# A change to a kernel

A Trainium2 kernel in raw Bass. Each change is traced through the code before it is run; then its result is given, and at the end why.

## The inputs

From the reference program:

~~~python
kernel_name = 'mk_gnn_resnorm_d2_gnn_r8_3ecc0a'
~~~

The reference program's inputs, by name, type and shape:

~~~text
x: float32 [6250, 128]
src: int32 [206250]
dst: int32 [206250]
edge_attr_128: float32 [206250, 128]
edge_attr_16: float32 [206250, 16]
edge_weight1: float32 [206250, 1]
L0_gnn_W_lin: float32 [128, 128]
L0_gnn_W_edge: float32 [128, 16]
L0_gnn_att_src: float32 [1, 4, 32]
L0_gnn_att_dst: float32 [1, 4, 32]
L0_gnn_att_edge: float32 [1, 4, 32]
L0_gnn_bias: float32 [128]
L0_gnn_ln_gamma: float32 [128]
L0_gnn_ln_beta: float32 [128]
L1_gnn_Wq: float32 [128, 128]
L1_gnn_Wk: float32 [128, 128]
L1_gnn_Wv: float32 [128, 128]
~~~

## The kernel

This version passes the check below. Parts that the changes do not touch are left out, as marked.

~~~python
import numpy as np
import concourse.bass as bass
from concourse import mybir
F32 = mybir.dt.float32
BF16 = mybir.dt.bfloat16
I32 = mybir.dt.int32
ALU = mybir.AluOpType
ACT = mybir.ActivationFunctionType
AX = mybir.AxisListType
P = 128
NODES, FEAT = 6250, 128
EDGES = 206250
HEADS0, HEADS1 = 4, 8
EDGE_DIM = 16
GROUP = 8
CHUNK_GROUPS = 12
CHUNK_TILES = GROUP * CHUNK_GROUPS
RUNS = P // HEADS0
RUN = CHUNK_TILES * P // RUNS
RUN_TILES = RUN // P
TILES = -(-EDGES // P)
CHUNKS = -(-TILES // CHUNK_TILES)
TILES0 = CHUNKS * CHUNK_TILES
GROUPS0 = TILES0 // GROUP
GROUPS1 = -(-TILES // GROUP)
LAST_TILES = TILES - (CHUNKS - 1) * CHUNK_TILES
LAST_GROUPS = -(-LAST_TILES // GROUP)
NODE_BLOCKS = -(-(NODES + P) // P)
NODE_ROWS = NODE_BLOCKS * P
MROW = FEAT + HEADS0
XROW = MROW + HEADS0
PARTS = 3
WIN = 42
KWIN = PARTS * WIN
# ... lines 35 to 40 left out
RING_COLS = 2 * CHUNK_TILES * XROW
# ... lines 42 to 45 left out
assert FIN_NODES == 1 << 9 and KWIN <= P and PASS_MUL * WIN >= 1 << PASS_SHIFT and GROUP * EDGE_DIM == P and CHUNKS % 2 == 1 and BATCHES % 2 == 0
assert RUN_TILES * RUNS == CHUNK_TILES and LAST_GROUPS % 2 == 0
# ... lines 48 to 51 left out
def window_starts(eng, regs, base_row, first_group, pass_no):
    eng.reg_load(regs, base_row[0:1, bass.DynSlice(first_group, len(regs))])
    out = []
    for reg in regs:
        eng.reg_add(reg, reg, pass_no * WIN)
        eng.reg_alu(reg, reg, NODES, op=ALU.min)
        out.append(eng.snap(reg, min_val=0, max_val=NODES))
    return out
def rows_start(eng, reg, fin_row, slot, pass_no):
    eng.reg_load(reg, fin_row[0:1, bass.DynSlice(slot, 1)])
    eng.reg_add(reg, reg, pass_no * FIN_NODES)
    eng.reg_alu(reg, reg, NODE_ROWS - FIN_NODES, op=ALU.min)
    return eng.snap(reg, min_val=0, max_val=NODE_ROWS - FIN_NODES)
# ... lines 65 to 67 left out
def program(nc, xT, xpad, src_idx0, src_tile, dst_tile, dst_row, dst_runs, base_rep, last_rep, base_row,
            ea_turned, ea, ew, w_linT, w_lin, att, w_edge, att_edge, wqkvT, rows, fin_row, ident, neg_ident, iota, node_of, own_tile, sel, sel_heads, fold,
            out):
    S = nc.alloc_semaphore
# ... lines 72 to 74 left out
    ai_table = nc.dram_tensor("ai_table", [NODE_ROWS, PARTS, HEADS0], BF16, kind="Internal").ap()
    q_table = nc.dram_tensor("q_table", [NODE_ROWS, PARTS, FEAT], BF16, kind="Internal").ap()
    x1_table = nc.dram_tensor("x1_table", [NODE_ROWS, FEAT], F32, kind="Internal").ap()
    kv_table = nc.dram_tensor("kv_table", [NODE_ROWS, 2 * FEAT], F32, kind="Internal").ap()
    ident_sb = sb("ident_sb", [P, P])
    iota_sb = sb("iota_sb", [P, WIN])
# ... lines 81 to 84 left out
    base_sb = sb("base_sb", [1, GROUPS0], I32)
    passes_sb = sb("passes_sb", [P, 1], I32)
    fin_sb = sb("fin_sb", [1, CHUNKS], I32)
    rows_sb = sb("rows_sb", [P, 3 * FEAT])
    w_sb = sb("w_sb", [P, 3 * FEAT])
# ... lines 90 to 93 left out
    idx1 = den_cols[:, 0:GROUPS1 * GROUP].bitcast(I32)
    we_att = sb("we_att", [P, GROUP * HEADS0])
# ... lines 96 to 99 left out
    x1_rows = ring[:, RING_COLS - NODE_ROWS:]
    work = sb("work", [P, 5 * GROUP * P])
    dst_all = [sb(f"dst_all{i}", [P, GROUP * P], I32) for i in range(2)]
    idx0 = [sb(f"idx{i}", [P, CHUNK_TILES], I32) for i in range(2)]
    idx0_in = [S(f"idx_in{i}") for i in range(2)]
    psum = nc.alloc_psum_tensor("psum", [P, 8 * 512], F32).ap()
# ... lines 106 to 117 left out
    w_lin_sb = ring[:, at + 16:at + 16 + FEAT]
# ... lines 119 to 122 left out
    W0 = FEAT + 2 * HEADS0
# ... lines 124 to 152 left out
    with nc.Block() as block:
        @block.sync
        def _(sp):
            for to, of in ((w_lin_sb, w_lin), (att_sb, att), (rhs0[:, 0:FEAT], w_linT), (w_edge_sb, w_edge),
# ... lines 157 to 162 left out
            with sp.Fori(0, PIECES) as i:
                sp.wait_ge(rows_copied, PIECE_PAIRS * (i + 2))
                sp.dma_start(x_table[bass.DynSlice(i * PIECE_NODES, PIECE_NODES), :].rearrange("(b p) w -> p b w", p=P),
                             table_rows[:, bass.DynSlice(i * 2 * PIECE_PAIRS, 2 * PIECE_PAIRS), :]).then_inc(rows_out, 16)
            sp.wait_ge(ai_split, 1)
            sp.dma_start(ai_table.rearrange("(b p) s h -> p b (s h)", p=P), ai_parts.rearrange("p b s h -> p b (s h)"))\
# ... lines 169 to 172 left out
        def _(pool):
            for to, of in ((dst_i, dst_tile), (base_i, base_rep), (last_i, last_rep), (base_sb, base_row), (fin_sb, fin_row)):
# ... lines 175 to 178 left out
            pool.memset(table_rows[:, :, FEAT:MROW], 1.0).then_inc(ones_set, 1)
            pool.dma_start(idx0[0], src_idx0[0, :, :]).then_inc(idx0_in[0], 16)
# ... lines 181 to 183 left out
        def _(pe):
# ... lines 185 to 188 left out
            def piece(i):
                for j in range(PIECE_PAIRS):
                    pe.wait_ge(rows_copied, PIECE_PAIRS * i + j + 1)
                    pe.wait_ge(ai_made, PIECE_PAIRS * i + j + 1)
                    for b in range(2):
                        last = pe.matmul(pair_ps[j][:, b * W0:(b + 1) * W0],
                                         xT_sb[:, i * PIECE_NODES + (2 * j + b) * P:][:, 0:P], rhs0, start=True, stop=True)
                    last.then_inc(rows_made, 1)
# ... lines 197 to 201 left out
        def _(act):
            act.sem_inc(rows_copied, PIECE_PAIRS)
            for i in range(PIECES):
                for j in range(PIECE_PAIRS):
# ... lines 206 to 208 left out
                    act.activation(pair[:, :, 0:FEAT], made[:, :, 0:FEAT], ACT.Copy)
                    act.activation(pair[:, :, MROW:XROW], made[:, :, FEAT:FEAT + HEADS0], ACT.Copy).then_inc(rows_copied, 1)
        @block.vector
        def _(dve):
# ... lines 213 to 216 left out
            dve.tensor_copy(rhs0[:, FEAT:W0], bank[0][:, 0:2 * HEADS0]).then_inc(folded_sb, 1)
            dve.tensor_tensor(out=we_att.rearrange("p (t h) -> p t h", h=HEADS0),
                              in0=bank[1][:, 0:HEADS0].unsqueeze(1).to_broadcast([P, GROUP, HEADS0]),
                              in1=own_tile_sb.rearrange("p (t h) -> p t h", h=HEADS0), op=ALU.mult)
            with dve.Fori(0, PIECES) as i:
                for j in range(PIECE_PAIRS):
                    dve.wait_ge(rows_copied, PIECE_PAIRS * (i + 1) + j + 1)
                    dve.tensor_copy(ai_all[:, bass.DynSlice((i * PIECE_PAIRS + j) * 2 * HEADS0, 2 * HEADS0)]
                                    .rearrange("p (b h) -> p b h", b=2),
                                    pair_ps[j].rearrange("p (b w) -> p b w", b=2)[:, :, FEAT + HEADS0:W0]).then_inc(ai_made, 1)
# ... lines 227 to 229 left out
            for part in range(1, PARTS):
# ... lines 231 to 235 left out
                last = dve.tensor_copy(ai_parts[:, :, part, :], per_block(ai_rest if part == 1 else ai_all))
            last.then_inc(ai_split, 1)
# ... lines 238 to 241 left out
            dve.tensor_tensor(out=drel.rearrange("p (g t) -> p g t", t=GROUP),
                              in0=dst_i.rearrange("p (g t) -> p g t", t=GROUP),
                              in1=base_i.unsqueeze(2).to_broadcast([P, GROUPS0, GROUP]), op=ALU.subtract)
# ... lines 245 to 255 left out
            dve.tensor_copy(fin_i[:, 1:CHUNKS],
                            base_i.rearrange("p (s g) -> p s g", g=CHUNK_GROUPS)[:, 1:CHUNKS, 0])
# ... lines 258 to 267 left out
    shared = dict(
        x_table=x_table, ai_table=ai_table, q_table=q_table, kv_table=kv_table, xpad=xpad,
        src_idx0=src_idx0, src_tile=src_tile, dst_row=dst_row, dst_runs=dst_runs, ea_turned=ea_turned,
        ea=ea, ew=ew, x1_table=x1_table, fin_sb=fin_sb, rows_sb=rows_sb, w_sb=w_sb, neg_ident_bf=neg_ident_bf, out=out, ident_sb=ident_sb, iota_sb=iota_sb,
        node_col=node_col, node_pass=node_pass, sel_sb=sel_sb, sel_heads_sb=sel_heads_sb, fold_sb=fold_sb,
        drel=drel, base_f=base_f, base_sb=base_sb, passes_sb=passes_sb, sumT=sumT, denT=denT,
        we_att=we_att, ring=ring, idx0=idx0, idx0_in=idx0_in, idx1=idx1, x1_rows=x1_rows, work=work, dst_all=dst_all, psum=psum, bank=bank, wide=wide)
# ... lines 275 to 277 left out
def layer0(nc, S, sb, shared):
    k = shared
    GP = GROUP * P
# ... lines 281 to 284 left out
    onehot = [part(GROUP * WIN).rearrange("p (t n) -> p t n", t=GROUP) for _ in range(2)]
    message = [part(GROUP * MROW).rearrange("p (t f) -> p t f", t=GROUP) for _ in range(2)]
    sum_rows = [part(MROW)[0:WIN, :] for _ in range(2)]
    onehotT = [part(GP // 2).bitcast(BF16)[0:KWIN, :] for _ in range(2)]
    ROWS = CHUNK_GROUPS * HEADS0
    dst_scores = part(GP)[0:ROWS, :]
    assert cut[0] <= 5 * GP
# ... lines 292 to 296 left out
    x_less, x1s, x1T = (again(FIN_NODES) for _ in range(3))
    kv_rows = again(2 * FIN_NODES)
    q_rows = again(PARTS * FIN_NODES // 2).bitcast(BF16).rearrange("p (b s f) -> p b s f", b=FIN, s=PARTS)
    assert used[0] <= cut[0] - GP
# ... lines 301 to 327 left out
    dst_all = k["dst_all"]
    ea_pair = [sb(f"ea_pair{i}", [P, 2, P]) for i in range(2)]
    idx = k["idx0"]
    runs_dst = sb("runs_dst", [P, RUN + 2], I32)
    ai_win = sb("ai_win", [KWIN, CHUNK_GROUPS * ROWS], BF16)
    zeros = sb("zeros", [1, 512], BF16)
    score = sb("score", [P, HEADS0, CHUNK_TILES])
    iota_pass = k["bank"][3][:, 0:WIN]
    ex_ps = k["bank"][3][:, P:P + HEADS0 * CHUNK_TILES].rearrange("p (h t) -> p h t", h=HEADS0)
# ... lines 337 to 341 left out
    assert used[0] + 5 * P <= cut[0] - GP
    carry = sb("carry", [1, HEADS0])
    x_rows = k["ring"][:, 0:2 * CHUNK_TILES * XROW].rearrange("p (t w) -> p t w", w=XROW)
    scores_ps = k["bank"][0][:, 0:CHUNK_TILES * HEADS0]
    dst_ps = k["wide"][0][0:ROWS, :]
    dst_turned = k["bank"][1][:, 0:GROUP * ROWS]
    runs_ps = k["bank"][1][:, 0:RUN]
    small_ps = k["bank"][2]
    rows_ps = [k["wide"][1][0:WIN, u * 512:u * 512 + MROW] for u in range(2)]
    sum_ps = [k["bank"][1 + u][:, 0:WIN] for u in range(2)]
    den_ps = [k["bank"][1 + u][0:HEADS0, P:P + WIN] for u in range(2)]
    idx_in = k["idx0_in"]
# ... lines 354 to 356 left out
    ea_in = [S(f"ea_in{i}") for i in range(2)]
    ea_used = S("ea_used")
    ai_in = [S(f"ai_in{i}") for i in range(2)]
    dst_in = [S(f"dst_in{i}") for i in range(2)]
    dst_used = S("dst_used")
    onehotT_made = S("onehotT_made")
    scores_added = S("scores_added")
    runs_in = S("runs_in")
    runs_used = S("runs_used")
    msg_made = S("msg_made")
# ... lines 367 to 373 left out
    zeros_set = S("zeros_set")
# ... lines 375 to 383 left out
    HALF = CHUNK_GROUPS // 2
    STEPS = 5
    run_ends = [ahead[:, RUN - 1:RUN], cols[:, 0:1], cols[:, 1:2]]
    with nc.Block() as block:
        @block.sync
        def _(sp):
            passes = sp.value_load(k["passes_sb"][0:1, 0:1], min_val=1, max_val=MAX_PASSES)
            visit = counter(sp, "sp_visit0")
            regs = [sp.alloc_register(f"sp_base0{u}") for u in range(2)]
            fin_visit = counter(sp, "sp_fin_visit")
            fin_reg = sp.alloc_register("sp_fin")
            def finish(s):
                with sp.Fori(0, passes) as r:
                    v = sp.snap(fin_visit)
                    start = rows_start(sp, fin_reg, k["fin_sb"], s, r)
                    sp.wait_ge(x_fin_used, v + 1)
                    sp.dma_start(blocks(x_fin), k["xpad"][bass.DynSlice(start, FIN_NODES), :]
                                 .rearrange("(b p) f -> p b f", p=P)).then_inc(x_fin_in, 16)
                    sp.reg_add(fin_visit, fin_visit, 1)
            def chunk(s):
# ... lines 404 to 429 stand in the diff
                finish(s - 1)
            finish(CHUNKS - 1)
        @block.gpsimd
        def _(pool):
            ALL = 16 * CHUNK_TILES
            def chunk(h, nth, s, tiles, before, following):
                wait_here(pool, idx_in[h], 16 * (nth + 1), pool_gate)
                wait_here(pool, rows_released, s + 1, pool_gate)
                for t in range(tiles):
                    pool.indirect_dma_start(x_rows[:, h * CHUNK_TILES + t, :], None, k["x_table"],
                                            bass.IndirectOffsetOnAxis(idx[h][:, t:t + 1], 0))\
                        .then_inc(gathered[h], 16)
                    if t == 4:
                        if before is not None:
                            pool.wait_ge(gathered[1 - h], before)
                            pool.sem_inc(chunk_ready, 1)
# ... lines 446 to 451 stand in the diff
                chunk(1, i, 2 * i + 1, CHUNK_TILES, ALL * (i + 1), 2 * i + 2)
                chunk(0, i + 1, 2 * i + 2, CHUNK_TILES, ALL * (i + 1), 2 * i + 3)
            chunk(1, PAIRS, CHUNKS - 2, CHUNK_TILES, ALL * (PAIRS + 1), CHUNKS - 1)
# ... lines 455 to 476 stand in the diff
                for half in range(2):
                    last = pe.matmul(dst_ps[:, half * 512:(half + 1) * 512], ai_win[:, g * ROWS:(g + 1) * ROWS],
                                     onehotT[g % 2][:, half * 512:(half + 1) * 512], start=False, stop=False)
                last.then_inc(scores_added, 1)
            def close_scores(s):
                for half in range(2):
                    last = pe.matmul(dst_ps[:, half * 512:(half + 1) * 512], zeros[:, 0:ROWS], zeros, start=False, stop=True)
                last.then_inc(scores_summed, 1)
                wait_here(pe, dst_copied, s + 1, pe_gate)
                for t in range(GROUP):
                    last = pe.transpose(dst_turned[:, t * ROWS:(t + 1) * ROWS], dst_scores[:, t * P:(t + 1) * P],
                                        k["ident_sb"][0:ROWS, 0:ROWS])
                last.then_inc(dst_score_turned, 1)
            def maxima(s):
                pe.wait_ge(dve_to_pe, STEPS * s + 1)
                for t in range(RUN_TILES):
                    last = pe.transpose(runs_ps[:, t * P:(t + 1) * P],
                                        score.rearrange("p h (c t) -> p (h c) t", t=RUN_TILES)[:, :, t], k["ident_sb"])
                last.then_inc(pe_to_dve, 1)
                pe.wait_ge(dve_to_pe, STEPS * s + 2)
                for c in range(3):
                    last = pe.transpose(small_ps[0:1, c * P:(c + 1) * P], run_ends[c], k["ident_sb"])
                last.then_inc(pe_to_dve, 1)
# ... lines 500 to 511 left out
            def sums_group(c, g):
                u = g % 2
                pe.wait_ge(msg_made, c + g + 1)
                for t in range(GROUP):
                    last = pe.matmul(rows_ps[u], onehot[u][:, t, :], message[u][:, t, :], start=t == 0, stop=t == GROUP - 1)
                last.then_inc(rows_summed, 1)
            def turn_sums(c, g):
                u = g % 2
                wait_here(pe, sum_rows_copied, c + g + 1, pe_gate)
                ident = k["ident_sb"][0:WIN, 0:WIN]
                pe.transpose(sum_ps[u], sum_rows[u][:, 0:FEAT], ident)
                pe.transpose(den_ps[u], sum_rows[u][:, FEAT:MROW], ident).then_inc(summed, 1)
            def finish(s):
                with pe.Fori(0, passes) as r:
                    v = pe.snap(fin_visit)
# ... lines 527 to 529 left out
                    for b in range(FIN):
                        last = pe.matmul(dn_ps[:, b * HEADS0:(b + 1) * HEADS0], dT[:, b * P:(b + 1) * P],
                                         k["fold_sb"], start=True, stop=True)
                    last.then_inc(fin_turned, 1)
                    wait_here(pe, x1_made, v + 1, pe_gate)
                    for b in range(FIN):
                        last = pe.transpose(y_ps[:, b * P:(b + 1) * P], x1s[:, b * P:(b + 1) * P], k["ident_sb"])
                    last.then_inc(x1_turned, 1)
                    wait_here(pe, x1T_copied, v + 1, pe_gate)
                    def query(parts):
                        for b in range(FIN):
                            to = q_ps[parts % 2][:, b * P:(b + 1) * P]
                            last = pe.matmul(to, x1T[:, b * P:(b + 1) * P], k["w_sb"][:, 0:FEAT], start=True, stop=parts == 0)
                            for part in range(parts):
                                last = pe.matmul(to, k["neg_ident_bf"], q_rows[:, b, part, :], start=False, stop=part == parts - 1)
                        last.then_inc(q_made, 1)
                    query(0)
                    for b in range(FIN):
                        last = pe.matmul(kv_ps[b // 2][:, b % 2 * 2 * FEAT:(b % 2 + 1) * 2 * FEAT], x1T[:, b * P:(b + 1) * P],
                                         k["w_sb"][:, FEAT:], start=True, stop=True)
                        if b % 2 == 1:
                            last.then_inc(kv_made, 1)
                    for part in range(1, PARTS):
                        wait_here(pe, q_part_copied, 2 * v + part, pe_gate)
# ... lines 554 to 573 stand in the diff
                    pe.reg_add(d_visit, d_visit, 1)
                wait_here(pe, sums_added, pe.snap(c_visit), pe_gate)
                close_scores(s + 1)
                finish(s)
            maxima(CHUNKS - 1)
            with pe.Fori(0, passes) as r:
# ... lines 580 to 588 stand in the diff
        def _(act):
            def copy_dst_scores(s):
                act.wait_ge(scores_summed, s + 1)
                act.activation(dst_scores, dst_ps, ACT.Copy).then_inc(dst_copied, 1)
            def exponentials(s):
                act.wait_ge(shifted, s + 1)
                act.activation(ahead, back, ACT.Exp)
                act.activation(cols[:, 5:6], cols[:, 4:5], ACT.Exp).then_inc(exp_done, 1)
                act.wait_ge(exT_done, s + 1)
                turned = runs_ps.rearrange("p (t q) -> p q t", t=RUN_TILES)
                act.activation(ex_ps.rearrange("p h (c t) -> p (h c) t", t=RUN_TILES), turned, ACT.Copy).then_inc(ex_copied, 1)
            def copy_sums(groups):
                with act.Fori(0, passes) as r:
                    c = act.snap(c_visit)
                    for g in range(groups):
# ... lines 604 to 606 left out
                    act.reg_add(c_visit, c_visit, groups)
# ... lines 608 to 611 left out
            def finish(s):
                with act.Fori(0, passes) as r:
                    v = act.snap(fin_visit)
                    start = rows_start(act, fin_reg, k["fin_sb"], s, r)
                    rows_of = lambda table: table[bass.DynSlice(start, FIN_NODES), :].rearrange("(b p) f -> p b f", p=P)
                    act.wait_ge(sums_added, act.snap(c_visit))
                    act.activation(sT, k["sumT"][:, bass.DynSlice(start, FIN_NODES)], ACT.Copy)
                    act.activation(dT, k["denT"][:, bass.DynSlice(start, FIN_NODES)], ACT.Copy).then_inc(sums_copied, 1)
# ... lines 620 to 624 left out
                    for b in range(FIN):
                        last = act.activation(x1s[:, b * FEAT:(b + 1) * FEAT], x1s[:, b * FEAT:(b + 1) * FEAT], ACT.Identity,
                                              bias=shift[:, b:b + 1], scale=rstd[1][:, b:b + 1])
                    last.then_inc(x1_made, 1)
                    act.wait_ge(x1_turned, v + 1)
                    act.activation(x1T, y_ps, ACT.Copy).then_inc(x1T_copied, 1)
                    act.dma_start(rows_of(k["x1_table"]), blocks(x1s)).then_inc(fin_out, 16)
# ... lines 632 to 644 left out
                    act.dma_start(k["q_table"][bass.DynSlice(start, FIN_NODES), :, :].rearrange("(b p) s f -> p b (s f)", p=P),
# ... lines 646 to 648 left out
                    act.reg_add(fin_visit, fin_visit, 1)
            copy_dst_scores(0)
            with act.Fori(0, CHUNKS - 1) as s:
                exponentials(s)
                copy_sums(CHUNK_GROUPS)
# ... lines 654 to 656 left out
            copy_sums(LAST_GROUPS)
            finish(CHUNKS - 1)
        @block.vector
        def _(dve):
# ... lines 661 to 664 left out
            regs = [dve.alloc_register(f"dve_base0{u}") for u in range(2)]
            before = dve.alloc_register("dve_base_before0")
            dve.memset(zeros, 0.0)
            dve.memset(ai_win, 0.0).then_inc(zeros_set, 1)
# ... lines 669 to 671 left out
            for credit, n in ((rows_released, 2), (ea_used, 2), (dst_used, 2), (scores_added, 2), (runs_used, 1),
# ... lines 673 to 679 left out
            def next_pass():
                dve.drain()
                for numbers in (k["node_pass"], iota_pass):
                    dve.tensor_scalar(numbers, numbers, float(WIN), None, ALU.add)
                dve.drain()
            def scores_onehot(u, v, group):
                dve.wait_ge(dst_in[u], 16 * (v + 1))
                dve.wait_ge(scores_added, 2 * v + u + 1)
                dve.tensor_scalar(onehotT[u], dst_all[u][0:KWIN, :], k["base_f"][0:KWIN, bass.DynSlice(group, 1)],
                                  k["node_pass"][0:KWIN, :], ALU.subtract, ALU.is_equal).then_inc(onehotT_made, 1)
                dve.drain().then_inc(dst_used, 1)
            def scores_so_far(s):
# ... lines 692 to 700 left out
                dve.tensor_copy(score.rearrange("p h (g t) -> p h g t", t=GROUP),
                                dst_turned.rearrange("p (t g h) -> p h g t", g=CHUNK_GROUPS, h=HEADS0))
                dve.drain()
                dve.tensor_tensor(out=score.rearrange("p h t -> p t h"), in0=score.rearrange("p h t -> p t h"),
                                  in1=scores_ps.rearrange("p (t h) -> p t h", h=HEADS0), op=ALU.add)
                dve.drain()
            def maxima(s):
                dve.wait_ge(chunk_ready, s + 1)
                dve.tensor_tensor(out=score.rearrange("p h t -> p t h"), in0=score.rearrange("p h t -> p t h"),
                                  in1=x_rows[:, bass.DynSlice((s % 2) * CHUNK_TILES, CHUNK_TILES), MROW:XROW],
# ... lines 711 to 759 left out
                dve.reg_load(regs[0], k["base_sb"][0:1, bass.DynSlice(s * CHUNK_GROUPS, 1)])
                first = dve.snap(regs[0], min_val=0, max_val=NODES)
                dve.wait_ge(exT_done, s + 1)
                column = k["sumT"][:, bass.DynSlice(first, 1)]
                dve.tensor_tensor(out=column, in0=column, in1=small_ps[:, 404:405], op=ALU.mult)
                column = k["denT"][:, bass.DynSlice(first, 1)]
                dve.tensor_tensor(out=column, in0=column, in1=small_ps[0:HEADS0, 406:407], op=ALU.mult)
                wait_here(dve, ex_copied, s + 1, dve_gate)
            def make(u, s, tile):
                dve.tensor_tensor(out=onehot[u], in0=iota_pass.unsqueeze(1).to_broadcast([P, GROUP, WIN]),
                                  in1=k["drel"][:, bass.DynSlice(s * CHUNK_TILES + tile, GROUP)].unsqueeze(2)
                                  .to_broadcast([P, GROUP, WIN]), op=ALU.is_equal)
                dve.tensor_tensor(
                    out=message[u].rearrange("p t (f h) -> p t f h", h=HEADS0),
                    in0=x_rows[:, bass.DynSlice((s % 2) * CHUNK_TILES + tile, GROUP), 0:MROW]
                    .rearrange("p t (f h) -> p t f h", h=HEADS0),
                    in1=ex_ps[:, :, bass.DynSlice(tile, GROUP)].rearrange("p h t -> p t h").unsqueeze(2)
                    .to_broadcast([P, GROUP, MROW // HEADS0, HEADS0]),
                    op=ALU.mult).then_inc(msg_made, 1)
            def add(u, start, group):
                dve.wait_ge(summed, group + 3)
                for sums, part in ((k["sumT"], sum_ps[u]), (k["denT"], den_ps[u])):
                    window = sums[:, bass.DynSlice(start, WIN)]
                    last = dve.tensor_tensor(out=window, in0=window, in1=part, op=ALU.add)
                last.then_inc(sums_added, 1)
            def finish(s):
                y, z, e = blocks(y_ps), blocks(z_ps), blocks(e_ps)
                bias, gamma, beta = (k["rows_sb"][:, i * FEAT:(i + 1) * FEAT].unsqueeze(1).to_broadcast([P, FIN, FEAT])
                                     for i in range(3))
                with dve.Fori(0, passes) as r:
                    v = dve.snap(fin_visit)
# ... lines 791 to 795 left out
                    dve.tensor_tensor(out=z.rearrange("p b (h d) -> p b h d", h=HEADS0),
                                      in0=y.rearrange("p b (d h) -> p b h d", h=HEADS0),
                                      in1=rden.rearrange("p (b h) -> p b h", h=HEADS0).unsqueeze(3)
                                      .to_broadcast([P, FIN, HEADS0, FEAT // HEADS0]), op=ALU.mult)
# ... lines 800 to 825 left out
                    dve.reg_add(fin_visit, fin_visit, 1)
            def messages(s, groups, more):
                wait_here(dve, fin_written, dve.snap(fin_visit) + 1, dve_gate)
                first_pass()
                with dve.Fori(0, passes) as r:
                    def pair(g, first):
                        v = dve.snap(c_visit)
                        d = dve.snap(d_visit)
                        tile = 2 * g * GROUP
                        make(0, s, tile)
                        if more:
                            scores_onehot(0, d, (s + 1) * CHUNK_GROUPS + 2 * g)
                        else:
                            dve.drain()
                        if not first:
                            add(1, dve.snap(before, min_val=0, max_val=NODES), 2 * v - 1)
                        make(1, s, tile + GROUP)
                        if more:
                            scores_onehot(1, d, (s + 1) * CHUNK_GROUPS + 2 * g + 1)
                        else:
                            dve.drain()
                        starts = window_starts(dve, regs, k["base_sb"], s * CHUNK_GROUPS + 2 * g, r)
                        dve.reg_mov(before, starts[1])
                        add(0, starts[0], 2 * v)
                        dve.reg_add(c_visit, c_visit, 1)
                        if more:
                            dve.reg_add(d_visit, d_visit, 1)
                    pair(0, True)
                    with dve.Fori(1, groups // 2) as g:
                        pair(g, False)
                    dve.drain()
                    add(1, dve.snap(before, min_val=0, max_val=NODES), 2 * dve.snap(c_visit) - 1)
# ... lines 858 to 860 left out
            with dve.Fori(0, passes) as r:
                with dve.Fori(0, HALF) as g:
                    v = dve.snap(d_visit)
                    for u in range(2):
                        scores_onehot(u, v, 2 * g + u)
                    dve.reg_add(d_visit, d_visit, 1)
                next_pass()
            scores_so_far(0)
            with dve.Fori(0, CHUNKS - 1) as s:
                maxima(s)
                messages(s, CHUNK_GROUPS, True)
# ... lines 872 to 874 left out
            messages(CHUNKS - 1, LAST_GROUPS, False)
            finish(CHUNKS - 1)
def spread(dve, y, stats, mv, count):
    for b in range(count):
        dve.bn_stats(stats[:, b, :], y[:, b, :])
    dve.drain()
    for b in range(count):
        dve.bn_aggr(mv[:, b, :], stats[:, b, :])
    dve.drain()
def inverse_root(dve, root, var, scratch):
    count = root.shape[1]
    less_half, t = scratch[:, 0:count], scratch[:, count:2 * count]
    dve.tensor_scalar(root, var, LN_EPS, None, ALU.add)
    dve.tensor_scalar(less_half, var, LN_EPS, -0.5, ALU.add, ALU.mult)
    dve.drain()
# ... lines 890 to 896 stand in the diff
        dve.tensor_tensor(out=t, in0=t, in1=less_half, op=ALU.mult)
        dve.drain()
        dve.scalar_tensor_tensor(out=root, in0=t, scalar=1.5, in1=root, op0=ALU.add, op1=ALU.mult)
    dve.drain()
def layer1(nc, S, sb, shared):
    k = shared
    GP = GROUP * P
    SLOTS = 4
    cut = [0]
    def part(cols):
        cut[0] += cols
        return k["ring"][:, cut[0] - cols:cut[0]]
    tiles3 = lambda t: t.rearrange("p (t n) -> p t n", t=GROUP)
    kv = [tiles3(part(2 * GP)) for _ in range(SLOTS)]
    w = [tiles3(part(GP)) for _ in range(SLOTS)]
    q_win = [part(FEAT // 2).bitcast(BF16)[0:KWIN, :] for _ in range(SLOTS)]
    prod = tiles3(part(GP))
    iota_pass = k["bank"][1][:, 0:WIN]
    message = [tiles3(part(GP)) for _ in range(2)]
    idx = k["idx1"]
    alpha = k["bank"][1][:, P:P + GROUP * HEADS1]
    edge_w = part(GROUPS1 * GROUP)
    assert cut[0] <= RING_COLS - NODE_ROWS
    GW = GROUP * WIN
    onehot = [tiles3(k["work"][:, u * GW:(u + 1) * GW]) for u in range(SLOTS)]
    onehotT = [k["work"][:, SLOTS * GW + u * GP // 2:SLOTS * GW + (u + 1) * GP // 2].bitcast(BF16)[0:KWIN, :] for u in range(2)]
    dst_all = k["dst_all"]
    sum_ps = [k["wide"][0][:, u * 512:u * 512 + WIN] for u in range(2)]
    q_ps = [k["psum"][:, 2 * 512:4 * 512], k["wide"][1]]
    edge_w_in = S("edge_w_in")
    idx_in = S("idx1_in")
    x1_in = S("x1_in")
    TURNS = 3
    kv_in = [[S(f"kv_in{i}_{c}") for c in range(TURNS)] for i in range(SLOTS)]
# ... lines 931 to 933 left out
    dst_in = [S(f"dst1_in{i}") for i in range(2)]
# ... lines 935 to 937 left out
    msg_made = S("msg1_made")
# ... lines 939 to 942 left out
    ROUNDS = -(-GROUPS1 // SLOTS)
    LAST_ROUND = GROUPS1 - (ROUNDS - 1) * SLOTS
    assert LAST_ROUND == 2 and ROUNDS > 2
    def counters(eng, name):
        return [counter(eng, f"{name}_{what}1") for what in ("groups", "rounds", "full_rounds")]
    def values(eng, counts):
        groups, rounds, full = (eng.snap(reg) for reg in counts)
        return groups, [rounds if j < LAST_ROUND else full for j in range(SLOTS)]
    def count_round(eng, counts, groups):
        eng.reg_add(counts[0], counts[0], groups)
        eng.reg_add(counts[1], counts[1], 1)
        if groups == SLOTS:
            eng.reg_add(counts[2], counts[2], 1)
    with nc.Block() as block:
        @block.sync
        def _(sp):
            passes = sp.value_load(k["passes_sb"][0:1, 0:1], min_val=1, max_val=MAX_PASSES)
            counts = counters(sp, "sp")
            regs = [sp.alloc_register(f"sp_base1{u}") for u in range(SLOTS)]
            def one_round(i, groups, r):
                n0, _ = values(sp, counts)
                starts = window_starts(sp, regs, k["base_sb"], SLOTS * i, r)
                for j in range(groups):
                    sp.wait_ge(onehotT_made, n0 + j + 1)
                    sp.dma_start(dst_all[j % 2], k["dst_row"][0:1, bass.DynSlice((SLOTS * i + j) * GP, GP)]
                                 .to_broadcast([P, GP])).then_inc(dst_in[j % 2], 16)
                    sp.wait_ge(msg_made, n0 + j + 1)
                    sp.dma_start(q_win[j], k["q_table"][bass.DynSlice(starts[j], WIN), :, :].rearrange("n s f -> (n s) f"))\
                      .then_inc(q_in[j], 16)
                    sp.dma_start(w[j].rearrange("p t f -> p (t f)"), k["ea"][bass.DynSlice(SLOTS * i + j, 1), :, :]
# ... lines 973 to 986 stand in the diff
            counts = counters(pool, "pool")
            LAG = 3
            def one_round(i, r):
                n0 = values(pool, counts)[0]
                groups = SLOTS if i < ROUNDS - 1 else LAST_ROUND
                for j in range(groups):
# ... lines 993 to 1000 stand in the diff
                        elif t == LAG and i:
                            arrived(i - 1, SLOTS - 1, r)
                count_round(pool, counts, groups)
            def arrived(i, j, r):
                in_a_pass = -(-(ROUNDS - (j >= LAST_ROUND) - i % TURNS) // TURNS)
# ... lines 1006 to 1012 stand in the diff
                    one_round(i, r)
                arrived(ROUNDS - 1, LAST_ROUND - 1, r)
        @block.tensor
        def _(pe):
            passes = pe.value_load(k["passes_sb"][0:1, 0:1], min_val=1, max_val=MAX_PASSES)
            counts = counters(pe, "pe")
            def spread(n, j, nth):
                pe.wait_ge(onehotT_made, n + 3)
                pe.wait_ge(q_in[j], 16 * (nth + 1))
                pe.wait_ge(q_used, n + 1)
                for t in range(GROUP):
                    last = pe.matmul(q_ps[j % 2][:, t * P:(t + 1) * P], onehotT[j % 2][:, t * P:(t + 1) * P], q_win[j],
                                     start=True, stop=True)
                last.then_inc(q_spread, 1)
            def sums(n, j):
                pe.wait_ge(msg_made, n + SLOTS + 1)
                pe.wait_ge(added, n + 1)
                for t in range(GROUP):
                    last = pe.matmul(sum_ps[j % 2], message[j % 2][:, t, :], onehot[j][:, t, :],
                                     start=t == 0, stop=t == GROUP - 1)
                last.then_inc(summed, 1)
            def one_round(groups):
                n0, uses = values(pe, counts)
                for j in range(groups):
                    if groups == SLOTS:
                        ahead = (j + 2) % SLOTS
                        spread(n0 + j + 2, ahead, uses[ahead] if j < 2 else uses[ahead] + 1)
                    sums(n0 + j, j)
                count_round(pe, counts, groups)
            with pe.Fori(0, passes) as r:
                n0, uses = values(pe, counts)
                for j in range(2):
                    spread(n0 + j, j, uses[j])
                with pe.Fori(0, ROUNDS - 1) as i:
                    one_round(SLOTS)
# ... lines 1048 to 1055 stand in the diff
            counts = counters(dve, "dve")
            regs = [dve.alloc_register(f"dve_base1{u}") for u in range(SLOTS)]
            before = dve.alloc_register("dve_base_before1")
            for credit, n in ((onehotT_made, 2), (q_spread, 2), (q_used, 2), (msg_made, SLOTS), (added, 2)):
                dve.sem_inc(credit, n)
            dve.memset(k["sumT"], 0.0)
            dve.tensor_copy(iota_pass, k["iota_sb"])
            dve.tensor_copy(k["node_pass"], k["node_col"])
            dve.drain()
            dve.wait_ge(edge_w_in, 16)
            def make_onehot(i, n, j):
                dve.wait_ge(dst_in[j % 2], 8 * n + 16 - 8 * (j % 2))
                dve.wait_ge(q_spread, n + 1)
                dve.tensor_scalar(onehotT[j % 2], dst_all[j % 2][0:KWIN, :], k["base_f"][0:KWIN, bass.DynSlice(i, 1)],
                                  k["node_pass"][0:KWIN, :], ALU.subtract, ALU.is_equal).then_inc(onehotT_made, 1)
                dve.tensor_tensor(out=onehot[j], in0=iota_pass.unsqueeze(1).to_broadcast([P, GROUP, WIN]),
                                  in1=k["drel"][:, bass.DynSlice(i * GROUP, GROUP)].unsqueeze(2)
                                  .to_broadcast([P, GROUP, WIN]), op=ALU.is_equal)
            def messages(i, n, j, nth):
# ... lines 1075 to 1077 left out
                dve.tensor_tensor(out=q, in0=q, in1=kv[j][:, :, 0:FEAT], op=ALU.mult)
# ... lines 1079 to 1086 left out
                dve.scalar_tensor_tensor(
                    out=by_tile, in0=by_tile, scalar=(FEAT // HEADS1) ** -0.5,
                    in1=edge_w[:, bass.DynSlice(i * GROUP, GROUP)].unsqueeze(2).to_broadcast([P, GROUP, HEADS1]),
                    op0=ALU.mult, op1=ALU.mult)
                dve.drain()
                dve.tensor_tensor(
                    out=message[j % 2].rearrange("p t (h d) -> p t h d", h=HEADS1),
                    in0=kv[j][:, :, FEAT:].rearrange("p t (h d) -> p t h d", h=HEADS1),
                    in1=by_tile.unsqueeze(3).to_broadcast([P, GROUP, HEADS1, FEAT // HEADS1]),
                    op=ALU.mult).then_inc(msg_made, 1)
            def add(n, j, start):
                dve.wait_ge(summed, n + 1)
                window = k["sumT"][:, bass.DynSlice(start, WIN)]
                dve.tensor_tensor(out=window, in0=window, in1=sum_ps[j % 2], op=ALU.add).then_inc(added, 1)
            def one_round(i, groups, first, r):
                n0, uses = values(dve, counts)
                starts = window_starts(dve, regs, k["base_sb"], SLOTS * i, r)
                for j in range(groups):
# ... lines 1105 to 1109 left out
                    elif not first:
                        add(n0 - 1, SLOTS - 1, dve.snap(before, min_val=0, max_val=NODES))
                dve.reg_mov(before, starts[groups - 1])
                count_round(dve, counts, groups)
            with dve.Fori(0, passes) as r:
# ... lines 1115 to 1118 left out
                with dve.Fori(1, ROUNDS - 1) as i:
# ... lines 1120 to 1122 left out
                add(values(dve, counts)[0] - 1, LAST_ROUND - 1, dve.snap(before, min_val=0, max_val=NODES))
                dve.drain()
                for numbers in (k["node_pass"], iota_pass):
                    dve.tensor_scalar(numbers, numbers, float(WIN), None, ALU.add)
                dve.drain()
def final(nc, S, sb, shared):
    k = shared
    B = BATCH * FEAT
# ... lines 1131 to 1138 left out
    x1 = k["x1_rows"]
# ... lines 1140 to 1146 left out
    with nc.Block() as block:
        @block.scalar
        def _(act):
            def copy(u, n):
                act.activation(sT[u], k["sumT"][:, bass.DynSlice(n * B, B)], ACT.Copy).then_inc(copied, 1)
            def batch(u, n, times_written, more):
# ... lines 1153 to 1158 left out
                for b in range(BATCH):
                    last = act.activation(o[u][:, b * FEAT:(b + 1) * FEAT], y[u][:, b * FEAT:(b + 1) * FEAT], ACT.Identity,
                                          bias=shift[u][:, b:b + 1], scale=rstd[u][:, b:b + 1])
                last.then_inc(made, 1)
# ... lines 1163 to 1166 left out
            with act.Fori(1, BATCHES // 2 - 1) as i:
# ... lines 1168 to 1172 left out
        def _(pool):
            pool.memset(half_neg, -0.5)
            pool.drain()
            with pool.Fori(0, BATCHES // 2) as i:
# ... lines 1177 to 1182 left out
        def _(pe):
            with pe.Fori(0, BATCHES // 2) as i:
                for u in range(2):
                    pe.wait_ge(copied, 2 * i + u + 1)
                    pe.wait_ge(added, 2 * i + u + 1)
                    for b in range(BATCH):
                        last = pe.transpose(k["wide"][u][:, b * P:(b + 1) * P], sT[u][:, b * P:(b + 1) * P], k["ident_sb"])
                    last.then_inc(turned, 1)
        @block.vector
        def _(dve):
            dve.sem_inc(added, 2)
            dve.sem_inc(made, 2)
            with dve.Fori(0, BATCHES // 2) as i:
                for u in range(2):
# ... lines 1197 to 1199 left out
                    dve.tensor_tensor(out=y[u], in0=k["wide"][u][:, 0:B], in1=x1[:, bass.DynSlice(n * B, B)], op=ALU.add)\
# ... lines 1201 to 1207 left out
        def _(sp):
            with sp.Fori(0, BATCHES // 2) as i:
                for u in range(2):
                    n = 2 * i + u
                    sp.wait_ge(made, n + 3)
                    sp.dma_start(k["out"][bass.DynSlice(n * BATCH * P, BATCH * P), :].rearrange("(b p) f -> p b f", p=P),
# ... lines 1214 to 1216 left out
def kernel(x, src, dst, edge_attr_128, edge_attr_16, edge_weight1, L0_gnn_W_lin, L0_gnn_W_edge,
# ... lines 1218 to 1227 left out
    slots1 = GROUPS1 * GROUP * P
    ea = np.concatenate([np.asarray(edge_attr_128), np.zeros((slots1 - EDGES, FEAT), f32)])
    ea16 = np.concatenate([np.asarray(edge_attr_16), np.zeros((slots - EDGES, EDGE_DIM), f32)])
    ew = np.concatenate([np.asarray(edge_weight1)[:, 0], np.zeros(slots1 - EDGES, f32)])
    xpad = np.concatenate([x, np.zeros((NODE_ROWS - NODES, FEAT), f32)])
# ... lines 1233 to 1245 left out
    arrays = {
        "xT": xpad.T, "xpad": xpad,
        "src_idx0": src_p.reshape(CHUNKS, CHUNK_TILES, P).transpose(0, 2, 1),
        "src_tile": src_p[:slots1].reshape(GROUPS1 * GROUP, P).T,
# ... lines 1250 to 1254 left out
        "dst_row": dst_p.reshape(1, -1),
        "ea_turned": ea16.reshape(GROUPS0, GROUP, P, EDGE_DIM).transpose(0, 1, 3, 2).reshape(GROUPS0, P, P),
        "ea": ea.reshape(GROUPS1, GROUP, P, FEAT).transpose(0, 2, 1, 3).reshape(GROUPS1, P, GROUP * FEAT), "ew": ew.reshape(GROUPS1 * GROUP, P).T,
        "w_linT": np.asarray(L0_gnn_W_lin).T[:, np.arange(FEAT).reshape(HEADS0, -1).T.ravel()], "w_lin": np.asarray(L0_gnn_W_lin),
# ... lines 1259 to 1261 left out
        "rows": np.broadcast_to(np.concatenate([np.asarray(v) for v in (L0_gnn_bias, L0_gnn_ln_gamma, L0_gnn_ln_beta)]),
                                (P, 3 * FEAT)),
        "ident": np.eye(P, dtype=f32),
        "neg_ident": -np.eye(P, dtype=f32),
        "fin_row": np.concatenate([np.zeros(1, i32), group_ends[CHUNK_GROUPS::CHUNK_GROUPS, 0]]).reshape(1, CHUNKS),
        "node_of": (np.arange(P) // PARTS).astype(f32).reshape(P, 1),
        "own_tile": np.kron(np.eye(GROUP, dtype=f32), np.ones((EDGE_DIM, HEADS0), f32)),
        "iota": np.broadcast_to(np.arange(WIN, dtype=f32), (P, WIN)),
        "sel": np.tile(sel4, (1, FEAT // HEADS0)),
# ... lines 1271 to 1277 left out
    args["out"] = nc.dram_tensor("out_dram", [NODE_ROWS, FEAT], F32, kind="ExternalOutput").ap()
# ... lines 1279 to 1281 left out
~~~

## The check

Each version is built for the chip and then run in the instruction-level simulator with its race detector on. The run must end, and the outputs must be finite and agree with the reference within bounds. A version can fail by a data race, a semaphore race, a deadlock, NaN or inf, wrong values, a read of memory that it has not written, or a refusal by the build. The simulator fills memory that was never written with NaN and refuses most reads of bytes that still belong to an earlier tile.

## Change 1, to the kernel above

~~~diff
--- before.py
+++ after.py
@@ -404,26 +404,24 @@
                 sp.wait_ge(runs_used, s + 1)
                 sp.dma_start(runs_dst, k["dst_runs"][bass.DynSlice(s, 1), :, :].rearrange("o p n -> (o p) n"))\
                   .then_inc(runs_in, 16)
-                with sp.Fori(0, HALF // 2) as g:
-                    for u in range(2):
-                        n = s * HALF + 2 * g + u
-                        sp.wait_ge(ea_used, n + 1)
-                        sp.dma_start(ea_pair[u], k["ea_turned"][bass.DynSlice(2 * n, 2), :, :].rearrange("g p e -> p g e"))\
-                          .then_inc(ea_in[u], 16)
                 with sp.Fori(0, passes) as r:
-                    with sp.Fori(0, HALF) as g:
-                        v = sp.snap(visit)
-                        first_group = s * CHUNK_GROUPS + 2 * g
-                        starts = window_starts(sp, regs, k["base_sb"], first_group, r)
-                        for u in range(2):
-                            sp.wait_ge(dst_used, 2 * v + u + 1)
-                            sp.dma_start(dst_all[u], k["dst_row"][0:1, bass.DynSlice((first_group + u) * GP, GP)]
-                                         .to_broadcast([P, GP])).then_inc(dst_in[u], 16)
-                            sp.wait_ge(scores_added, 2 * v + u + 1)
-                            sp.dma_start(ai_win[:, bass.DynSlice((2 * g + u) * (ROWS + HEADS0), HEADS0)],
-                                         k["ai_table"][bass.DynSlice(starts[u], WIN), :, :].rearrange("n s h -> (n s) h"))\
-                              .then_inc(ai_in[u], 16)
-                        sp.reg_add(visit, visit, 1)
+                    with sp.Fori(0, HALF // 2) as i:
+                        for e in range(2):
+                            v = sp.snap(visit)
+                            first_group = s * CHUNK_GROUPS + 4 * i + 2 * e
+                            sp.wait_ge(ea_used, v + 1)
+                            sp.dma_start(ea_pair[e], k["ea_turned"][bass.DynSlice(first_group, 2), :, :]
+                                         .rearrange("g p e -> p g e")).then_inc(ea_in[e], 16)
+                            starts = window_starts(sp, regs, k["base_sb"], first_group, r)
+                            for u in range(2):
+                                sp.wait_ge(dst_used, 2 * v + u + 1)
+                                sp.dma_start(dst_all[u], k["dst_row"][0:1, bass.DynSlice((first_group + u) * GP, GP)]
+                                             .to_broadcast([P, GP])).then_inc(dst_in[u], 16)
+                                sp.wait_ge(scores_added, 2 * v + u + 1)
+                                sp.dma_start(ai_win[:, bass.DynSlice((4 * i + 2 * e + u) * (ROWS + HEADS0), HEADS0)],
+                                             k["ai_table"][bass.DynSlice(starts[u], WIN), :, :].rearrange("n s h -> (n s) h"))\
+                                  .then_inc(ai_in[u], 16)
+                            sp.reg_add(visit, visit, 1)
             chunk(0)
             with sp.Fori(1, CHUNKS) as s:
                 chunk(s)
@@ -446,6 +444,8 @@
                         if following is not None:
                             pool.dma_start(idx[1 - h], k["src_idx0"][bass.DynSlice(following, 1), :, :]
                                            .rearrange("o p n -> (o p) n")).then_inc(idx_in[1 - h], 16)
+                        else:
+                            pool.dma_start(idx[1 - h], k["src_tile"][:, 0:CHUNK_TILES]).then_inc(idx_in[1 - h], 16)
             chunk(0, 0, 0, CHUNK_TILES, None, 1)
             PAIRS = CHUNKS // 2 - 1
             with pool.Fori(0, PAIRS) as i:
@@ -455,22 +455,23 @@
             chunk(0, PAIRS + 1, CHUNKS - 1, LAST_TILES, ALL * (PAIRS + 1), None)
             pool.wait_ge(gathered[0], ALL * (PAIRS + 1) + 16 * LAST_TILES)
             pool.sem_inc(chunk_ready, 1)
+            pool.wait_ge(idx_in[1], 16 * (PAIRS + 2))
         @block.tensor
         def _(pe):
             passes = pe.value_load(k["passes_sb"][0:1, 0:1], min_val=1, max_val=MAX_PASSES)
             d_visit = counter(pe, "pe_d_visit0")
             fin_visit = counter(pe, "pe_fin_visit")
             c_visit = counter(pe, "pe_c_visit0")
-            def open_scores(s):
-                for g in range(CHUNK_GROUPS):
-                    if g % 2 == 0:
-                        pe.wait_ge(ea_in[g // 2 % 2], 16 * (s * (HALF // 2) + g // 4 + 1))
-                    last = pe.matmul(scores_ps[:, g * GROUP * HEADS0:(g + 1) * GROUP * HEADS0],
-                                     ea_pair[g // 2 % 2][:, g % 2, :], k["we_att"], start=True, stop=True)
-                    if g % 2 == 1:
-                        last.then_inc(ea_used, 1)
+            def open_scores():
                 for half in range(2):
                     pe.matmul(dst_ps[:, half * 512:(half + 1) * 512], zeros[:, 0:ROWS], zeros, start=True, stop=False)
+            def edge_scores(d, g):
+                e = g // 2 % 2
+                pe.wait_ge(ea_in[e], 16 * (d * (HALF // 2) + g // 4 + 1))
+                for u in range(2):
+                    last = pe.matmul(scores_ps[:, (g + u) * GROUP * HEADS0:(g + u + 1) * GROUP * HEADS0],
+                                     ea_pair[e][:, u, :], k["we_att"], start=True, stop=True)
+                last.then_inc(ea_used, 1)
             def scores_group(d, g):
                 pe.wait_ge(onehotT_made, d * CHUNK_GROUPS + g + 1)
                 pe.wait_ge(ai_in[g % 2], 16 * (d * HALF + g // 2 + 1))
@@ -554,20 +555,24 @@
                         query(part)
                     pe.reg_add(fin_visit, fin_visit, 1)
             pe.wait_ge(zeros_set, 1)
-            open_scores(0)
+            open_scores()
             with pe.Fori(0, passes) as r:
                 d = pe.snap(d_visit)
                 for g in range(CHUNK_GROUPS):
+                    if g % 2 == 0:
+                        edge_scores(d, g)
                     scores_group(d, g)
                 pe.reg_add(d_visit, d_visit, 1)
             close_scores(0)
             with pe.Fori(0, CHUNKS - 1) as s:
                 maxima(s)
-                open_scores(s + 1)
+                open_scores()
                 with pe.Fori(0, passes) as r:
                     c, d = pe.snap(c_visit), pe.snap(d_visit)
                     for g in range(CHUNK_GROUPS):
                         sums_group(c, g)
+                        if g % 2 == 0:
+                            edge_scores(d, g)
                         scores_group(d, g)
                         turn_sums(c, g)
                     pe.reg_add(c_visit, c_visit, CHUNK_GROUPS)
@@ -580,9 +585,7 @@
                 c = pe.snap(c_visit)
                 for g in range(LAST_GROUPS):
                     sums_group(c, g)
-                    if g:
-                        turn_sums(c, g - 1)
-                turn_sums(c, LAST_GROUPS - 1)
+                    turn_sums(c, g)
                 pe.reg_add(c_visit, c_visit, LAST_GROUPS)
             finish(CHUNKS - 1)
         @block.scalar
@@ -890,7 +893,7 @@
     dve.tensor_scalar(root.bitcast(I32), root.bitcast(I32), 1, None, ALU.arith_shift_right)
     dve.drain()
     dve.tensor_scalar(root.bitcast(I32), root.bitcast(I32), -1, ROOT_MAGIC, ALU.mult, ALU.add)
-    for _ in range(4):
+    for _ in range(3):
         dve.drain()
         dve.tensor_tensor(out=t, in0=root, in1=root, op=ALU.mult)
         dve.drain()
@@ -973,14 +976,11 @@
                                  .rearrange("o p n -> (o p) n")).then_inc(w_in[j], 16)
                 count_round(sp, counts, groups)
             sp.dma_start(idx, k["src_tile"]).then_inc(idx_in, 16)
-            sp.dma_start(k["x1_rows"].rearrange("p (b f) -> p b f", f=FEAT),
-                         k["x1_table"].rearrange("(b p) f -> p b f", p=P)).then_inc(x1_in, 16)
             with sp.Fori(0, passes) as r:
                 wait_here(sp, msg_made, values(sp, counts)[0] + SLOTS, sp_gate)
                 with sp.Fori(0, ROUNDS - 1) as i:
                     one_round(i, SLOTS, r)
                 one_round(ROUNDS - 1, LAST_ROUND, r)
-            sp.wait_ge(x1_in, 16)
         @block.gpsimd
         def _(pool):
             passes = pool.value_load(k["passes_sb"][0:1, 0:1], min_val=1, max_val=MAX_PASSES)
@@ -993,8 +993,11 @@
                     wait_here(pool, msg_made, n0 + j + 1, pool_gate)
                     for t in range(GROUP):
                         tile = (SLOTS * i + j) * GROUP + t
+                        if tile == CHUNK_TILES:
+                            pool.wait_ge(idx_in, 16)
+                        index = k["idx0"][1] if tile < CHUNK_TILES else idx
                         pool.indirect_dma_start(kv[j][:, t, :], None, k["kv_table"],
-                                                bass.IndirectOffsetOnAxis(idx[:, tile:tile + 1], 0))\
+                                                bass.IndirectOffsetOnAxis(index[:, tile:tile + 1], 0))\
                             .then_inc(kv_in[j][i % TURNS], 16)
                         if t == LAG and j:
                             arrived(i, j - 1, r)
@@ -1006,7 +1009,6 @@
                 times = r * in_a_pass + (i // TURNS + 1)
                 wait_here(pool, kv_in[j][i % TURNS], times * (16 * GROUP), pool_gate)
                 pool.sem_inc(kv_ready, 1)
-            pool.wait_ge(idx_in, 16)
             with pool.Fori(0, passes) as r:
                 wait_here(pool, msg_made, values(pool, counts)[0] + SLOTS, pool_gate)
                 for i in range(ROUNDS):
@@ -1048,8 +1050,11 @@
                 one_round(LAST_ROUND)
         @block.scalar
         def _(act):
-            act.wait_ge(idx_in, 16)
             act.dma_start(edge_w, k["ew"]).then_inc(edge_w_in, 16)
+            act.wait_ge(msg_made, GROUPS1 // 2)
+            act.dma_start(k["x1_rows"].rearrange("p (b f) -> p b f", f=FEAT),
+                          k["x1_table"].rearrange("(b p) f -> p b f", p=P)).then_inc(x1_in, 16)
+            act.wait_ge(x1_in, 16)
         @block.vector
         def _(dve):
             passes = dve.value_load(k["passes_sb"][0:1, 0:1], min_val=1, max_val=MAX_PASSES)
~~~

### Trace

1. Hunks in diff order.
 - Layer 0 SP `chunk`: the `ea_pair` loads move into the pass loop and count by `visit`; `ea_in`, `ea_used`, `dst_all`, `ai_win` are involved.
 - Layer 0 Pool: when `following is None`, `idx[1]` is filled from `src_tile[:, 0:96]`, with a closing wait on `idx_in[1]`.
 - Layer 0 PE: `open_scores` loses the edge matmuls, and `edge_scores(d, g)` writes `scores_ps` (bank 0) inside the passes.
 - Layer 0 PE, last chunk: `turn_sums(c, g)` directly follows `sums_group(c, g)`; `sum_ps`, `den_ps`, `rows_ps`.
 - `inverse_root`: 3 iterations in place of 4.
 - Layer 1 SP: the `x1_rows` load and its wait go.
 - Layer 1 Pool: tiles below 96 use `idx0[1]`, and the `idx_in` wait moves to tile 96.
 - Layer 1 ACT: the `idx_in` wait goes; a wait on `msg_made`, the `x1_rows` load and its wait come in.

2. Constants. TILES = 1612, CHUNKS = 17, LAST_TILES = 76, LAST_GROUPS = 10, HALF = 6, PAIRS = 7, GROUPS1 = 202, ROUNDS = 51, LAST_ROUND = 2. ROWS = 48, RING_COLS = 192 * 136 = 26112, NODE_ROWS = 6400.

3. Do the SP and PE counts of `ea_in` agree? SP visit v = 6d + 2i + e, with d counting (chunk, pass). It loads groups 4i+2e and 4i+2e+1 into `ea_pair[e]`. PE at g = 4i+2e takes e = `g // 2 % 2` and waits for 16 * (3d + i + 1).
 First trips: g=0 waits 16 on e=0, g=2 waits 16 on e=1, g=4 waits 32 on e=0. At d=5, g=10 (i=2, e=1) it waits 16*18; SP has by then issued 5*3+3 = 18 loads into buffer 1. They agree, for any number of passes, since `d_visit` counts passes and `visit` rises by six in each.

4. Can a load overwrite a buffer in use? `sp.wait_ge(ea_used, v + 1)` has a DVE credit of 2. v=2 needs 3, meaning the PE increment of visit 0, the last reader of `ea_pair[0]`. The increment sits on the last of the two matmuls, and the Trainium skill's TensorE page says matmuls complete in program order. The full 16 is awaited, and one load per semaphore is in flight. Closed.

5. Do the `ai_win` columns still match? `(4i+2e+u) * 52` is block g at 48g plus 4g, for g = 0..11; the last ends at 576 = 12*48. `first_group` tops out at 16*12+10 = 202, and its pair stays inside GROUPS0 = 204. Closed.

6. Is there a cycle? SP's order within a visit is ea(v), then dst and ai for 2v and 2v+1. ea(v) needs edge work of visit v-2, which precedes `scores_group` of group 2v-4. The existing `scores_added` wait already reaches group 2v-2 at u=0 of the next visits, so the new wait is no later than what SP waits for anyway. PE runs `sums_group`, then `edge_scores`; `sums_group` needs `make`, which DVE issues before `scores_onehot`. SP can therefore always run ahead. No cycle.

7. Is `scores_ps` rewritten while DVE reads it? DVE reads it in `scores_so_far(s)`, which precedes its `maxima(s)`. PE waits `dve_to_pe` in `maxima(s)` before any new edge matmul. The writes now come later than before, still ahead of `close_scores`, whose turned result DVE consumes. Waits in the left-out part of `scores_so_far` cannot be checked line by line.
 Every edge matmul has `start=True, stop=True` on its own 32 columns, so bit clearing in bank 0 harms nothing. The accumulating `dst_ps` must lie in other banks, for its 1024 columns and `scores_ps` are both live until read. Repeated passes write the same values. All twelve groups are covered at even g with u = 0, 1.

8. Layer 0 Pool: is `idx[1]` free when refilled? The only call with `following=None` is the last, h=0. At t=4 it first waits `gathered[1] >= ALL * 8`, all gathers of chunks 1, 3, ..., 15. So its readers have finished. Earlier loads of `idx[1]` number PAIRS+1 = 8; the new one makes 9, and `16 * (PAIRS + 2)` = 144 matches. No other waiter on `idx_in[1]` is pending beyond 128. Shapes are [128, 96] both sides, int32, DRAM to SBUF. Closed.

9. Layer 1 Pool: does `idx0[1]` hold the right indices? `src_tile` is `src_p` with tile in the column and slot in the partition, the same layout as the whole `idx`; columns 0..95 are tiles 0..95. The bytes are an allocation of `program`, named in `shared`, and nothing printed writes them later. Pool itself waited for the DMA.
 `for i in range(ROUNDS)` unrolls, so `tile` is an integer. Tile 96 is group 12: round 3, j=0, t=0, and the wait for 16 is met there before `idx` is first read. Later passes repeat the wait harmlessly. `idx` overlays `den_cols`, and it is still loaded after layer 0's block, as the SP line stands. Closed.

10. Last-chunk PE order: is `sum_ps[u]` overwritten before DVE's `add(g-2)` read it? DVE order: make(2k), add(2k-1), make(2k+1), add(2k). So make(g) follows add(g-2) in each parity. `sums_group` waits `msg_made` c+g+1, attached to make(g)'s second operation; VectorE is strict FIFO per the Trainium skill's PSUM page, so that completion covers the add. For g=2, make(2) follows add(0). For g=9, make(9) follows add(7). Across a pass, make(0) comes after the closing add(1) and drains.
 Bank check: turning g uses bank 1+g%2, while DVE may be in add(g-1) on the other bank. `rows_ps` halves are in separate 512-column banks, and PE has waited for the copy of g before `sums_group(g+1)`.

11. Does that order hang? PE at turn(0) needs ACT's copy of group 0, which follows `rows_summed`. DVE makes 0 and 1 with no wait on `summed`, then add(0) waits 3 = credit 2 plus turn(0). PE reaches it. `sum_rows[u]` is rewritten for g only after sums(g), which follows turn(g-2). The ACT copy's own waits are left out; with `rows_summed` as trigger it closes.

12. Three Newton steps. The bit guess is within about 3.4 percent; each step squares the error by 1.5: about 1.7e-3, 4.5e-6, 3e-11. The fp32 rounding of the integer line near 1.6e9 costs about 1e-5 in the guess, which vanishes. Three reach fp32 precision, and the result ends in `root` each time.

13. ACT in layer 1. `edge_w` occupies ring columns 15616..17232 (8192+4096+256+1024+2048 = 15616). The dropped `idx_in` wait guarded no shared byte, as `idx` is elsewhere and `edge_w_in` still guards the reader. `msg_made` rises from credit 4 by 202 per pass, so 101 is always reached, with DVE the only incrementer and no printed reset.
 `x1_rows` starts at 26112 - 6400 = 19712, above layer 1's 17232. `x1_table` was written in layer 0. The DMA is legal from ACT, the wait `x1_in` 16 precedes the block end, and `final` reads afterwards. Does DVE depend on ACT after 101? No, only on `edge_w_in`, issued first. Closed.

14. Weighing. No fault follows from the printed lines. The riskiest new access is PE's turn into `sum_ps[u]` in the last chunk, closed by `pe.wait_ge(msg_made, c + g + 1)` behind DVE's add. Next is the `idx[1]` refill, closed by `pool.wait_ge(gathered[1 - h], before)`. What remains is unseen: waits in left-out lines and register pressure on SP's two-fold body. The forecast is a pass.

Verdict before the run: it passes the check (chance of passing: 84 in 100).

### Result

The version failed with a data race.

~~~text
RaceCondition: Single-core race (core 0)
WRITE(ai_win) without proper synchronization with prior op WRITE(ai_win) which is DVE instruction #51, but this WRITE is only synchronized with DVE instructions through #49. The current op is SDMA packets on HWDGE queue of SP (qSPDynamicHW) engines 0,1,2,3,4,5,6,7,8,9,10,11,12,13 (#18 on engine 0).
Prior Instruction I-3554 : DVE Memset out=[dt.uint32@ai_win_set:[[288, 126], [1, 288]]] mode=Const constant=0  update:S[zeros_set]++1
Current Instruction I-530 :  SP DMACopy out=[dt.bfloat16@ai_win_set:R[SP_tmp_524][[576, 126], [1, 4]], R64[SP_bcreg0_lo:SP_bcreg0_hi]] in=[dt.bfloat16@ai_table_set:R[SP_tmp_528][[4, 126], [1, 4]], R64[SP_bcreg0_lo:SP_bcreg0_hi]] queue=qSPDynamicHW mode=Copy oob_is_err=True cce_op=AluOpType.bypass single_packet=False ant_dge_precooked=True  update:S[ai_in0]+=16
~~~

## Trying a fix

SP's first kind of DMA into `ai_win` can overwrite or be overwritten by DVE's `dve.memset(ai_win, 0.0)`, instruction #51; SP is ordered only behind DVE #49. At visit 0 the waits on `runs_used`, `ea_used`, `dst_used` and `scores_added` are met by opening credits. These credits are sequencer increments, so they do not show that the memset before them has completed. Formerly the third `ea_pair` load, n = 2, waited for `ea_used` 3: credit 2 plus a PE matmul behind `pe.wait_ge(zeros_set, 1)`. All of `ai_win` came after it. The change interleaves the loads and puts visit 0 and 1 `ai_win` DMAs before that wait. SP must wait for the memset's own increment. One wait before `chunk(0)` covers every later load. PE already has this wait.

~~~diff
--- before.py
+++ after.py
@@ -423,4 +423,5 @@
                                   .then_inc(ai_in[u], 16)
                             sp.reg_add(visit, visit, 1)
+            sp.wait_ge(zeros_set, 1)
             chunk(0)
             with sp.Fori(1, CHUNKS) as s:
~~~

`zeros_set` rises with the completion of the `ai_win` memset, so every `ai_win` DMA now follows it. The wait adds no cycle: SP's first wait, on `runs_used`, already needs a DVE credit issued after both memsets. The semaphore is raised once in the printed lines, and a second waiter takes nothing from PE. The remaining risk is a second fault of this large change, hidden so far by the early stop, in layer 0's last chunk or in layer 1. Chance of passing: 85 in 100.

The patched version passed the check.

The run confirms that one wait on `zeros_set` is enough for the check; the patched version was not run on a chip. It cures the fault and keeps the whole change. It gives up the freedom of the first `runs_dst`, `ea_pair` and `dst_all` loads to start before the memset ends. "visit 0 and 1" is too wide for the exposure: visit 1 needs `dst_used` >= 3, one more than the credit, given by a DVE drain behind the memset. The statement that the credits are sequencer increments rests on a left-out line: the body of layer 0's credit loop is not printed. Layer 1 prints `dve.sem_inc(credit, n)` for its own credits, and the message, which leaves SP ordered only through DVE #49, agrees with that form. "SP must wait for the memset's own increment" is too strict: any wait that can be met only after the memset has completed would do.

## Why change 1 failed

The deciding rule is on the Trainium skill's PSUM page: an increment by a `nop` or a semaphore instruction does not by itself signal completion of earlier engine work, while one attached to the engine instruction does. Before the change, the finished loop of `ea_pair` loads carried SP past PE's wait on the memset. A chip has no order here either: a late memset could zero loaded scores. Timing may often hide it; not run.

The trace in hindsight. Step 6 went wrong in scope. It tested the moved `ea_used` waits only for a cycle and said that the new wait "is no later than what SP waits for anyway". It never asked what the removed loop had ordered. Step 5 checked only the columns of `ai_win`, not its earlier writer, and step 4 checked only `ea_pair`, although it named the credit of 2.

Counting visit 0 would have shown that no printed wait of SP in this block orders its first `ai_win` load behind the memset, if the credits are plain sequencer increments as in layer 1, with no drain before them: at u = 0, three thresholds of 1 against three credits of 2, and no `zeros_set` wait on SP. The u = 1 load of visit 0 is equally exposed, since `dst_used` >= 2 and `scores_added` >= 2 are also met by credit.

Step 14 ranked `sum_ps` and `idx[1]` as the riskiest accesses and left out SP's first write of `ai_win`. Its sentence "No fault follows from the printed lines" gave a clearance that the printed waits did not support: only left-out lines could have ordered that write.

To carry over. When a loop of loads is moved or removed, count what its waits demanded beyond the initial credits. If that excess carried the order behind an initial memset, the first DMA into that buffer needs another wait that is met only after the memset has completed; the memset's own semaphore is the plainest one.
